# A change to a kernel

A Trainium2 kernel in raw Bass. Each change is traced through the code before it is run; then its result is given, and at the end why.

## The inputs

From the reference program:

~~~python
kernel_name = 'mk_adaln_d1_jaxref_r4_3e44fa'
_drawn_inputs = setup_inputs
def setup_inputs(seed: int=0):
    np.random.seed(seed)
    _w = jnp.asarray
    def _L0_attn_setup():
        import jax, jax.numpy as jnp
        import numpy as np
        DIM = 256
        HEADS = 16
        HEAD_DIM = DIM // HEADS
        ROPE_BASE = 500000.0
        SCALE = HEAD_DIM ** (-0.5)
        def _rope_cos_sin(T, dtype=jnp.float32):
            inv_freq = 1.0 / ROPE_BASE ** (jnp.arange(0, HEAD_DIM, 2, dtype=jnp.float32) / HEAD_DIM)
            t = jnp.arange(T, dtype=jnp.float32)
            freqs = t[:, None] * inv_freq[None, :]
            emb = jnp.concatenate([freqs, freqs], axis=-1)
            return (jnp.cos(emb).astype(dtype), jnp.sin(emb).astype(dtype))
        def _rotate_half(x):
            x1, x2 = jnp.split(x, 2, axis=-1)
            return jnp.concatenate([-x2, x1], axis=-1)
        def _apply_rope(x, cos, sin):
            return x * cos + _rotate_half(x) * sin
        key = jax.random.key(seed)
        k1, k2, k3 = jax.random.split(key, 3)
        B, T = (4, 1024)
        x = jax.random.normal(k1, (B, T, DIM), dtype=jnp.float32)
        W_qkv = jax.random.normal(k2, (DIM, 3 * DIM), dtype=jnp.float32) * DIM ** (-0.5)
        W_out = jax.random.normal(k3, (DIM, DIM), dtype=jnp.float32) * DIM ** (-0.5)
        return {'x': x, 'W_qkv': W_qkv, 'W_out': W_out}
    _L0_attn_in = _L0_attn_setup()
    def _L0_ffn_setup():
        import jax, jax.numpy as jnp
        import numpy as np
        E = 8
        K = 2
        CF = 1.25
        key = jax.random.key(seed)
        kx, kr, kg, ku, kd = jax.random.split(key, 5)
        D, F = (256, 1024)
        x = jax.random.normal(kx, (4, 512, D), dtype=jnp.float32)
        router_w = 0.02 * jax.random.normal(kr, (E, D), dtype=jnp.float32)
        wg = jax.random.normal(kg, (E, D, F), dtype=jnp.float32) / np.sqrt(D)
        wu = jax.random.normal(ku, (E, D, F), dtype=jnp.float32) / np.sqrt(D)
        wd = jax.random.normal(kd, (E, F, D), dtype=jnp.float32) / np.sqrt(F)
        return {'x': x, 'router_w': router_w, 'wg': wg, 'wu': wu, 'wd': wd}
    _L0_ffn_in = _L0_ffn_setup()
    _L0_c = _w((lambda *s: np.random.randn(*s).astype(np.float32) * 0.05)(2, 256))
    _L0_wmod = _w((lambda *s: np.random.randn(*s).astype(np.float32) * 0.05)(256, 6 * 256) * 256 ** (-0.5))
    _d = {'L0_attn_x': _L0_attn_in['x'], 'L0_attn_W_qkv': _L0_attn_in['W_qkv'], 'L0_attn_W_out': _L0_attn_in['W_out'], 'L0_ffn_router_w': _L0_ffn_in['router_w'], 'L0_ffn_wg': _L0_ffn_in['wg'], 'L0_ffn_wu': _L0_ffn_in['wu'], 'L0_ffn_wd': _L0_ffn_in['wd'], 'L0_c': _L0_c, 'L0_wmod': _L0_wmod}
    _x0 = _d['L0_attn_x']
    _d['L0_attn_x'] = jax.random.normal(jax.random.fold_in(jax.random.key(seed), 1), (2, 2048, 256), dtype=_x0.dtype)
    del _x0
    return _d
def setup_inputs(seed=0):
    import zlib
    import numpy as np
    out = dict(_drawn_inputs(seed))
    spreads = {}
    factors = {'L0_attn_W_qkv': 7.195, 'L0_attn_W_out': 6.558}
    for name, (base, spread) in spreads.items():
        noise = np.random.default_rng([zlib.crc32(name.encode()), seed]).standard_normal(out[name].shape)
        drawn = base * np.exp(spread * noise) if base else spread * noise
        out[name] = jnp.asarray(drawn.astype(out[name].dtype))
    for name, factor in factors.items():
        out[name] = (out[name] * factor).astype(out[name].dtype)
    return out
~~~

## The kernel

This version passes the check below. Parts that the changes do not touch are left out, as marked.

~~~python
from contextlib import ExitStack
import concourse.bass as bass
# ... lines 3 to 9 stand in the diff
AXY = mybir.AxisListType.XY
B, T, D = 2, 2048, 256
H, HD = 16, 16
HALF = HD // 2
N = B * T
NT = N // P
TB = NT // B
KC = D // P
HC = H // KC
E, TOPK, F = 8, 2, 1024
# ... lines 20 to 30 left out
LAG = TB + 2
GATE_STEP = 5
Q_SCALE = float(HD) ** -0.5
# ... lines 34 to 40 stand in the diff
NV = 2
# ... lines 42 to 47 left out
class Step:
    def __init__(self, k, j, rep):
        self.k, self.j, self.rep = k, j, rep
    def t(self, off):
        return self.k * 2 + (self.j + off)
    def par(self, off):
        return (self.j + off) % 2
    def half(self, off):
        return self.k + (self.j + off) // 2
def wait(eng, sem, value):
    if isinstance(value, int) and value <= 0:
        return
    assert isinstance(value, int) or bass.sinput_min_value(value) > 0
    eng.wait_ge(sem, value)
# ... lines 62 to 64 left out
def steps(eng, emit, segments):
    for lo, hi, looped in segments:
# ... lines 67 to 69 left out
                emit(Step(k, 1, lo + 1))
# ... lines 71 to 80 stand in the diff
    r = s.rep
    u = r - LAG
# ... lines 83 to 89 stand in the diff
    out_t = out_rows.rearrange("(n p) d -> n p d", p=P)
# ... lines 91 to 96 left out
    with ExitStack() as ctx:
        def sb(name, shape, dt=F32):
            return ctx.enter_context(nc.sbuf_tensor(name, shape, dt))
        def sem(name):
            return ctx.enter_context(nc.semaphore(name))
        bank = [ctx.enter_context(nc.psum_tensor(f"bank{i}", [P, 512], F32)) for i in range(8)]
        const_sb = sb("const_sb", [P, 3 * P + HC + E])
        ident = const_sb[:, 0:P]
# ... lines 105 to 112 left out
        before, zeros_b = sb("before", [P, P], BF16), sb("zeros_b", [P, P], BF16)
        ones_b = sb("ones_b", [P, P], BF16)
        ones_f = sb("ones_f", [P, P])
# ... lines 116 to 118 left out
        routerT = sb("routerT", [P, KC, E])
# ... lines 120 to 123 left out
        mod_row = sb("mod_row", [B, 4, D])
# ... lines 125 to 128 left out
        half_neg = sb("half_neg", [P, 1])
        iota_s = sb("iota_s", [P, P], BF16)
# ... lines 131 to 138 stand in the diff
        unit = sb("unit", [P, DIGITS])
# ... lines 140 to 161 left out
        def sa(name, shape, dt=F32):
            return own.enter_context(nc.sbuf_tensor(name, shape, dt))
# ... lines 164 to 176 left out
        rot = [sa(f"rot{i}", [P, 2 * D]) for i in range(2)]
        neg, feat = sa("neg", [P, 2 * D]), sa("feat", [P, 2 * D])
        vx = [sa(f"vx{i}", [P, KC, P + 1]) for i in range(2)]
        qT = [sa(f"qT{i}", [P, D]) for i in range(2)]
        kvb = [sa(f"kvb{b}", [P, KC, P + HC]) for b in range(B)]
        q_in = [sa(f"q_in{i}", [P, D]) for i in range(2)]
# ... lines 183 to 197 stand in the diff
        side = sb("side", [P, 2 * P], BF16)
        reset = sb("reset", [P, 2 * E, NT])
# ... lines 200 to 207 left out
        hid_l = [sb(f"hid_l{i}", [P, CAP], F32R) for i in range(2)]
# ... lines 209 to 221 stand in the diff
        def kept_at(j):
# ... lines 223 to 225 left out
        ld_c, ld_mod, ld_const, ld_w = sem("ld_c"), [sem(f"ld_mod{i}") for i in range(2)], sem("ld_const"), sem("ld_w")
# ... lines 227 to 233 stand in the diff
        tr_h, hT_d, qk_done, qkv_done, neg_d = (sem(n) for n in ("tr_h", "hT_d", "qk_done", "qkv_done", "neg_d"))
        hTh_d, hTl_d = sem("hTh_d"), sem("hTl_d")
        rope_m, rope_d, v_done, exp_d, feat_d = (sem(n) for n in ("rope_m", "rope_d", "v_done", "exp_d", "feat_d"))
        tr_q, qT_d, kv_d, kvb_d, kvb_link = (sem(n) for n in ("tr_q", "qT_d", "kv_d", "kvb_d", "kvb_link"))
        o_d, dmax, drec, att_d = sem("o_d"), sem("dmax"), sem("drec"), sem("att_d")
# ... lines 239 to 245 stand in the diff
        in_d, tn_d, ri_d = sem("in_d"), sem("tn_d"), sem("ri_d")
        band_d, diag_d, place_d, spot_d = (sem(n) for n in ("band_d", "diag_d", "place_d", "spot_d"))
        facts_d, look_d, idx_d = (sem(n) for n in ("facts_d", "look_d", "idx_d"))
        raw_a, raw_b, sp_h, sp_l = (sem(n) for n in ("raw_a", "raw_b", "sp_h", "sp_l"))
# ... lines 250 to 259 left out
        def _(sp):
# ... lines 261 to 276 left out
            def step(s):
                on = stages(s)
                if on["qload"]:
                    o = 1 - LAG
                    wait(sp, o_d, s.t(o - 1))
                    wait(sp, st_q[s.par(o)], (s.half(o) + 1) * 16)
                    sp.dma_start(q_in[s.par(o)][:, :], q_store[s.t(o)]).then_inc(ld_q[s.par(o)], 16)
                if on["xrload"]:
# ... lines 285 to 298 stand in the diff
                if on["xload"] and s.rep >= -2:
# ... lines 300 to 320 left out
                if 0 <= s.rep - (LAG + 1) < WEIGHT_LOADS:
                    part = s.rep - (LAG + 1)
                    load_weights(0, 0, raw_a, parts=(part,))
                    load_weights(0, FC // 2, raw_b, parts=(part,))
            steps(sp, step, ATT)
# ... lines 326 to 332 stand in the diff
            sp.wait_ge(trx_d, XG)
# ... lines 334 to 351 left out
        def _(pool):
            nc.gpsimd.memset(ones_f[:, :], 1.0).then_inc(plink_s, 1)
            pool.wait_ge(plink_s, 1)
            nc.gpsimd.affine_select(out=ident, in_=ones_f[:, :], compare_op=ALU.is_equal, fill=0.0, base=0,
                                    pattern=[[1, P]], channel_multiplier=-1).then_inc(id_d, 1)
# ... lines 357 to 360 left out
            for i in range(2):
                nc.gpsimd.memset(vx[i][:, :, P:P + 1], 1.0).then_inc(plink_s, 1)
            pool.wait_ge(plink_s, 6)
            nc.gpsimd.affine_select(out=before[:, :], in_=zeros_b[:, :], compare_op=ALU.is_gt, fill=-1.0, base=0,
# ... lines 365 to 371 stand in the diff
            nc.gpsimd.iota(vals[:, :, 0], pattern=[[0, NT]], base=0, channel_multiplier=1,
                           allow_small_or_imprecise_dtypes=True).then_inc(plink_s, 1)
            nc.gpsimd.iota(vals[:, :, 1], pattern=[[P, NT]], base=0, channel_multiplier=0,
                           allow_small_or_imprecise_dtypes=True).then_inc(plink_s, 1)
# ... lines 376 to 384 left out
            def step(s):
# ... lines 386 to 399 left out
                if on["trh"] and spared(s):
                    wait(pool, hTh_d, s.t(2))
                    nc.gpsimd.tensor_tensor(hT_l[s.par(1)][:, :, :], hT[:, :, :], hT_h[s.par(1)][:, :, :].bitcast(F32),
                                            ALU.subtract).then_inc(hTl_d, 1)
                if on["scale2"]:
# ... lines 405 to 413 stand in the diff
                    if s.rep + o == 0:
                        pool.wait_ge(ld_all, 3 * B * 16)
                    wait(pool, norm2, s.t(o + 1))
                    wait(pool, h2_d, s.t(o))
# ... lines 418 to 424 stand in the diff
                    wait(pool, rope_m, s.t(1))
                    wait(pool, feat_d, s.t(-1))
# ... lines 427 to 437 stand in the diff
                        out=xg[par][:, a, :], out_offset=None, in_=h2_rows,
                        in_offset=bass.IndirectOffsetOnAxis(ap=g_idx[par][:, a:a + 1], axis=0))\
                        .then_inc(ga_d[next(g for g, t in enumerate(ROW_GROUPS) if a in t)], 16)
            def scatter(e, par):
                wait_apart(pool, sc_d, e * CT * 16 + 16, apart)
                for a in range(CT):
                    wait_apart(pool, ym_d, e * CT + a + 1, apart)
                    nc.gpsimd.indirect_dma_start(
                        out=out_rows, out_offset=bass.IndirectOffsetOnAxis(ap=s_idx[par][:, a:a + 1], axis=0),
# ... lines 447 to 453 stand in the diff
            gather(0, 0)
# ... lines 455 to 467 left out
        def _(act):
# ... lines 469 to 472 left out
            act.wait_ge(ld_c, 16)
# ... lines 474 to 482 stand in the diff
                if s.rep < 2:
                    act.wait_ge(plink_s, 6)
                nc.scalar.copy(vx[s.par(0)][:, :, 0:P], v_ps.rearrange("p (c n) -> p c n", c=KC)).then_inc(v_done, 1)
            def step(s):
# ... lines 487 to 492 left out
                if on["trh"]:
# ... lines 494 to 498 left out
                    for k in range(KC):
                        ins = nc.scalar.activation(hT[:, k, :], hT_ps[:, k, :], ACT.Identity,
                                                   bias=mod_col[:, 0, k, b:b + 1], scale=mod_col[:, 1, k, b:b + 1])
                    ins.then_inc(hT_d, 1)
                if on["norm"] and on["att"]:
                    wait(act, scale1, s.t(3))
                    wait(act, tr_h, s.t(2))
                    nc.scalar.activation(hn[:, :], x_in[s.par(2)][:, :], ACT.Identity, bias=sh1[:, :],
                                         scale=rs1[:, :]).then_inc(norm1, 1)
# ... lines 508 to 518 left out
                if on["feat"]:
                    wait(act, rope_d, s.t(0))
                    wait(act, feat_d, s.t(-1))
                    nc.scalar.activation(neg[:, :], rot[s.par(-1)][:, :], ACT.Relu, scale=-1.0).then_inc(neg_d, 1)
                if on["qkv"] and not on["att"]:
# ... lines 524 to 530 stand in the diff
                    wait(act, y_d, s.t(o))
# ... lines 532 to 556 stand in the diff
# ... lines 557 to 615 left out
        def _(dve):
            chain = [0]
            def link(ins):
                chain[0] += 1
                ins.then_inc(link_s, 1)
                dve.wait_ge(link_s, chain[0])
# ... lines 622 to 630 left out
            def w_low(i):
                sl = slice(i * D, (i + 1) * D)
                dve.wait_ge(act_pre, 2 + i)
                return V.tensor_tensor(wqkv_l[:, :, sl], wqkv_sb[:, :, sl], wqkv_h[:, :, sl].bitcast(F32), ALU.subtract)
            def mod_rows(part):
                g_ps = (row_ps[0][:, 0:D], row_ps[1][:, D:])
# ... lines 637 to 644 stand in the diff
                    return
                i = (part - 1) % 2
# ... lines 647 to 652 left out
                if part == 7:
                    link(V.tensor_scalar(gate_mag[:, :, :], gate_mag[:, :, :], GATE_MIN, None, ALU.max))
# ... lines 655 to 660 stand in the diff
                                mod_all[:, b, 0, :].unsqueeze(1).to_broadcast([P, KC, D]), ALU.mult).then_inc(dve_pre, 1)
# ... lines 662 to 671 left out
            def variance2(s, o):
                variance(st2, mv2, bn2, ag2, s.t(o + 1))
                wait(dve, scale2, s.t(o - 1))
                finish_stats(mv2, nm2[s.par(o)], ve2[s.par(o)], ag2, stat2, s.t(o + 1))
# ... lines 676 to 712 stand in the diff
                    dve.wait_ge(act_pre, 2)
# ... lines 714 to 754 left out
                if s.rep == -1:
                    w_low(2).then_inc(dve_pre, 1)
                if on["feat"]:
# ... lines 758 to 790 stand in the diff
                        link(RED(fold[:, :], ident.rearrange("p (q r) -> p r q", q=Q), AX, ALU.add))
                    V.tensor_copy(same_r[:, :].rearrange("p (q r) -> p q r", q=Q),
# ... lines 793 to 798 stand in the diff
                    b = s.rep // TB - 1
                    dve.wait_ge(kv_d, s.rep - 1)
                    V.tensor_tensor(kvb[b][:, :, 0:P], kv_ps[:, :, 0:P],
                                    blk[:, 0:P].unsqueeze(1).to_broadcast([P, KC, P]), ALU.mult)
# ... lines 803 to 809 stand in the diff
            V.tensor_copy(val[:, :], valI[:, :]).then_inc(val_d, 1)
            dve.wait_ge(val_d, 1)
            def count_round(n):
                limits = first_cand[:, n // HIGH, :] if n in (0, HIGH) else cand[:, :]
                for d in range(2):
                    ins = V.tensor_scalar(hit[:, d, :], val[:, :], limits[:, d:d + 1], 0.0, ALU.is_ge,
# ... lines 816 to 847 left out
            def place_masks(part):
                lo, hi = PLACES[part]
                tb = thr_b[:, lo:hi].unsqueeze(1).to_broadcast([P, NT, hi - lo])
                for k, op in enumerate((ALU.is_gt, ALU.is_equal)):
                    ins = TT(mask2[:, k, lo:hi, :].rearrange("p e n -> p n e"), wgt[:, :, lo:hi], tb, op)
# ... lines 853 to 1052 left out
        def _(pe):
            MM = nc.tensor.matmul
            TR = nc.tensor.transpose
# ... lines 1056 to 1070 left out
            def product(out, x, w, cols):
                n = 0
                for k in range(KC):
                    for j, i in ((0, 0), (0, 1), (1, 0)):
                        ins = MM(out, x[j][:, k, :], w[i][:, k, cols], start=n == 0, stop=n == 3 * KC - 1)
                        n += 1
                return ins
            def mod_rows(i):
                pe.wait_ge(ld_rest, 64)
                for k in range(KC):
                    at = 2 * D + i * 2 * D
                    last = MM(row_ps[i], cT[:, k, :], wmod_sb[:, k, at:at + 2 * D], start=k == 0, stop=k == KC - 1)
                if i == 1:
# ... lines 1084 to 1089 stand in the diff
                    wait(pe, norm1, s.t(2))
# ... lines 1091 to 1102 left out
                if on["kv"]:
                    wait(pe, feat_d, s.t(-1))
                    wait(pe, qT_d, s.t(-2))
                    if on["trh"]:
                        wait(pe, hT_d, s.t(2))
                    for k in range(KC):
                        last = TR(qT_ps[:, k * P:(k + 1) * P], feat[:, k * P:(k + 1) * P], ident[:, :])
                    last.then_inc(tr_q, 1)
                if on["qkv"]:
                    wait(pe, v_done, s.t(0))
                    if s.rep == 0:
                        pe.wait_ge(dve_pre, 5)
                    product(v_ps, (hT_h[s.par(0)], hT_l[s.par(0)]), (wqkv_h, wqkv_l), slice(2 * D, 3 * D))\
                        .then_inc(qkv_done, 1)
                if on["kv"]:
# ... lines 1118 to 1124 left out
                    for k in range(KC):
                        last = MM(kv_ps[:, k, :], feat[:, D + k * P:D + (k + 1) * P], vx[s.par(-2)][:, k, :],
                                  start=False, stop=False, skip_group_check=True)
# ... lines 1128 to 1133 stand in the diff
                    if alone(s):
                        wait(pe, oT_d, s.t(o))
                    else:
                        wait(pe, x2_d, s.t(o))
# ... lines 1138 to 1140 left out
                if on["att"]:
                    o = -LAG
                    b = (s.rep + o) // TB
                    if s.rep == LAG:
                        pe.wait_ge(dve_pre, 6)
                    if s.rep in (LAG, NT + 2):
# ... lines 1147 to 1164 stand in the diff
                    wait(pe, oT_d, s.t(o + 1))
                    if (s.rep + o) % TB == 0:
                        pe.wait_ge(dve_pre, 7 + b)
                    if alone(s):
                        wait(pe, x2_d, s.t(o))
# ... lines 1170 to 1188 stand in the diff
            last.then_inc(r_pe, 1)
            for n in range(DIGITS):
# ... lines 1191 to 1194 left out
                MM(bank[1][:, 2:3], same_n[:, :], cnt_a[:, :], start=False, stop=False, skip_group_check=True)
# ... lines 1196 to 1204 stand in the diff
                    cols = slice(k * (hi - lo) * NT, (k + 1) * (hi - lo) * NT)
# ... lines 1206 to 1220 left out
            def transpose_x(e, par, g, first=False):
# ... lines 1222 to 1226 left out
                for k in range(KC):
                    for j, a in enumerate(tiles):
                        at = (k * len(tiles) + j) * P
                        last = TR(bank[(0, 1, 7)[g] if first else 7][:, at:at + P], xg[par][:, a, k * P:(k + 1) * P], ident[:, :])
# ... lines 1231 to 1237 stand in the diff
            def gate_up(e, par, f, first=False):
# ... lines 1239 to 1386 left out
~~~

## The check

Each version is built for the chip and then run in the instruction-level simulator with its race detector on. The run must end, and the outputs must be finite and agree with the reference within bounds. A version can fail by a data race, a semaphore race, a deadlock, NaN or inf, wrong values, a read of memory that it has not written, or a refusal by the build. The simulator fills memory that was never written with NaN and refuses most reads of bytes that still belong to an earlier tile.

## Change 1, to the kernel above

~~~diff
--- before.py
+++ after.py
@@ -3,7 +3,7 @@
 from concourse import mybir
 P = 128
 F32, F32R = mybir.dt.float32, mybir.dt.float32r
-BF16, I32 = mybir.dt.bfloat16, mybir.dt.int32
+BF16, I32, U32 = mybir.dt.bfloat16, mybir.dt.int32, mybir.dt.uint32
 ALU = mybir.AluOpType
 ACT = mybir.ActivationFunctionType
 AX = mybir.AxisListType.X
@@ -34,7 +34,8 @@
 LN_EPS, DEN_EPS, TOPW_EPS, GATE_MIN = 1e-5, 1e-6, 1e-6, 0.25
 TOP_BIT = 29
 PLACES = ((0, 1), (1, E))
-EARLY = NT - 6
+GROUPS = ((0, TB), (TB, NT - 8), (NT - 8, NT))
+CHOICE = 9
 DIGITS = (TOP_BIT + 1) // 2
 HIGH = 8
 LOW_BITS = 2 * (DIGITS - HIGH)
@@ -71,10 +72,12 @@
         else:
             for s in range(lo, hi):
                 emit(Step(s // 2, s % 2, s))
-ATT = [(-3, TB + 8, False), (TB + 8, NT - 4, True),
-       (NT - 4, NT + 6, False), (NT + 6, NT + TB, True), (NT + TB, NT + TB + 7, False)]
+ATT = [(-3, NT + TB + 7, False)]
 def spared(s):
     return 2 <= s.rep < TB
+FIRST_CHOICE = NT + 6
+SECOND_CHOICE = NT + LAG - 5
+EX_STEPS = (FIRST_CHOICE, SECOND_CHOICE)
 def alone(s):
     return s.rep >= NT + 6
 def stages(s):
@@ -83,7 +86,7 @@
     on = lambda t: 0 <= t < NT
     return dict(xload=on(r + 4), stats=on(r + 3), norm=on(r + 2), trh=on(r + 1), qkv=on(r), feat=on(r - 1), kv=on(r - 2), qstore=on(r - 3),
                 qload=on(u + 1), xrload=on(u), att=on(u), proj=on(u - 1), scale2=on(u - 2), second=on(u - 3),
-                trh2=on(u - 4), logit=on(u - 5))
+                trx2=on(u - 2), logit=on(u - 3), h2st=on(u - 4))
 def build_program(nc, x, w_qkv, w_out, router, wg, wu, wd, c, wmod, rope, consts, out):
     xt = x.rearrange("b (n p) d -> (b n) p d", p=P)
     out_rows = out.rearrange("b t d -> (b t) d")
@@ -131,8 +134,12 @@
         warm = sb("warm", [1, 1])
         ahead = sb("ahead", [1, 1])
         logits = sb("logits", [P, NT, E])
-        small = [sb(f"small{i}", [P, NT]) for i in range(8)]
-        rev = sb("rev", [P, E])
+        rs2 = sb("rs2", [P, NT])
+        col_r = sb("col_r", [P, KC, 2 * B, E])
+        router_c, router_0 = sb("router_c", [P, KC, B * E]), sb("router_0", [P, B * E])
+        ranked, place_of = sb("ranked", [P, NT, E]), sb("place_of", [P, NT, E], U32)
+        total, den, pair_w = sb("total", [P, NT]), sb("den", [P, NT]), sb("pair_w", [P, NT, 2])
+        e_id = sb("e_id", [P, E], U32)
         wgt = sb("wgt", [P, NT, E])
         cand, below = sb("cand", [P, 3]), sb("below", [P, 3])
         won, beats = sb("won", [P, 1]), sb("beats", [P, 3])
@@ -183,15 +190,16 @@
         den_m, den_r = sa("den_m", [P, KC, HC]), sa("den_r", [P, KC, HC])
         att, attT = sa("att", [P, D]), sa("attT", [P, D])
         x_re = [sa(f"x_re{i}", [P, D]) for i in range(2)]
-        x2 = [sa(f"x2_{i}", [P, D]) for i in range(2)]
+        x2 = [sa(f"x2_{i}", [P, D]) for i in range(3)]
         st2, mv2 = sa("st2", [P, 6]), sa("mv2", [P, 2])
         nm2, ve2 = ([sa(f"{n}_{i}", [P, 1]) for i in range(2)] for n in ("nm2", "ve2"))
-        rs2, sh2 = sa("rs2", [P, 1]), sa("sh2", [P, 1])
+        sh2 = sa("sh2", [P, 1])
         xn2, xm2 = [sa(f"xn2_{i}", [P, D]) for i in range(2)], sa("xm2", [P, D])
         h2 = [sa(f"h2_{i}", [P, D]) for i in range(2)]
-        h2T = sa("h2T", [P, D])
+        x2T = sa("x2T", [P, D])
         own.close()
-        big = [sb(f"big{i}", [P, NT, E]) for i in range(8)]
+        over, ex = sb("over", [P, NT, E]), sb("ex", [P, NT, E])
+        pair = sb("pair", [P, NT, 2, E])
         valI, val = sb("valI", [P, 2 * P], I32), sb("val", [P, 2 * P])
         restI, rest_v = sb("restI", [P, 2 * P], I32), sb("rest_v", [P, 2 * P])
         hit = sb("hit", [P, 2, 2 * P], BF16)
@@ -209,13 +217,16 @@
         yo = sb("yo", [P, CT, D])
         qk_ps = bank[0][:, :]
         v_ps = bank[1][:, 0:D]
-        h2T_ps = bank[6][:, 0:D]
+        x2T_ps = bank[6][:, 0:D]
+        colr_ps = bank[6][:, P:P + KC * 2 * B].rearrange("p (k j) -> p k j", k=KC)
+        sumr_ps = bank[6][:, 2 * P:2 * P + 2 * B * E]
         o_ps = bank[2][:, 0:KC * (P + HC)].rearrange("p (c n) -> p c n", c=KC)
-        lg_ps = [bank[6][:, D:D + E], bank[4][:, 0:E]]
+        def lg_ps(s, t):
+            return bank[t % 2][:, 0:E] if alone(s) else bank[2][:, KC * (P + HC):KC * (P + HC) + E]
         kv_ps = bank[3][:, 0:KC * (P + 1)].rearrange("p (c n) -> p c n", c=KC)
         hT_ps = bank[4][:, 0:D].rearrange("p (c n) -> p c n", c=KC)
         qT_ps = bank[4][:, D:2 * D]
-        ex = bank[5][:, :]
+        exf = bank[5][:, :]
         oT_ps = [bank[7][:, 0:D], bank[5][:, 0:D]]
         y_ps = bank[7][:, D:2 * D]
         row_ps = (bank[2][0:B, :], bank[7][0:B, :])
@@ -227,7 +238,8 @@
         id_d, ld_wv, ld_blk, ld_rope = sem("id_d"), sem("ld_wv"), sem("ld_blk"), sem("ld_rope")
         ld_rest, st_mod, ld_ga, ld_all = sem("ld_rest"), sem("st_mod"), sem("ld_ga"), sem("ld_all")
         ld_x, ld_q, ld_xr = ([sem(f"{n}{i}") for i in range(2)] for n in ("ld_x", "ld_q", "ld_xr"))
-        st_q, st_x2, st_h2 = ([sem(f"{n}{i}") for i in range(2)] for n in ("st_q", "st_x2", "st_h2"))
+        st_q, st_h2 = ([sem(f"{n}{i}") for i in range(2)] for n in ("st_q", "st_h2"))
+        st_x2 = [sem(f"st_x2{i}") for i in range(3)]
         pe_pre, act_pre, dve_pre, pool_pre = sem("pe_pre"), sem("act_pre"), sem("dve_pre"), sem("pool_pre")
         link_s, plink_s = sem("link_s"), sem("plink_s")
         bn1, ag1, stat1, pow1, scale1, norm1 = (sem(n) for n in ("bn1", "ag1", "stat1", "pow1", "scale1", "norm1"))
@@ -239,7 +251,9 @@
         tr_o, oT_d, y_d, x2_d = sem("tr_o"), sem("oT_d"), sem("y_d"), sem("x2_d")
         bn2, ag2, stat2, pow2, scale2 = (sem(n) for n in ("bn2", "ag2", "stat2", "pow2", "scale2"))
         norm2, pm2, h2_d = sem("norm2"), sem("pm2"), sem("h2_d")
-        tr_h2, h2T_d, lg_d, lgc = sem("tr_h2"), sem("h2T_d"), sem("lg_d"), sem("lgc")
+        tr_x2, x2T_d, lg_d, lgc = sem("tr_x2"), sem("x2T_d"), sem("lg_d"), sem("lgc")
+        max_d, pick_d, choice_d, ex_d = sem("max_d"), sem("pick_d"), sem("choice_d"), sem("ex_d")
+        row_d, colr_d, colr_z, sumr_d, router_d = (sem(n) for n in ("row_d", "colr_d", "colr_z", "sumr_d", "router_d"))
         r_dve, r_act, r_pe = sem("r_dve"), sem("r_act"), sem("r_pe")
         cnt_d, cnta_d, tot_d, won_d, cand_d, val_d = (sem(n) for n in ("cnt_d", "cnta_d", "tot_d", "won_d", "cand_d", "val_d"))
         pre_d = sem("pre_d")
@@ -285,14 +299,15 @@
                     o = -LAG
                     wait(sp, x2_d, s.t(o - 1))
                     sp.dma_start(x_re[s.par(o)][:, :], xt[s.t(o)]).then_inc(ld_xr[s.par(o)], 16)
-                if on["trh2"]:
+                if on["h2st"]:
                     o = -LAG - 4
                     wait(sp, h2_d, s.t(o + 1))
                     sp.dma_start(h2_t[s.t(o)], h2[s.par(o)][:, :]).then_inc(st_h2[s.par(o)], 16)
                 if on["scale2"]:
                     o = -LAG - 2
                     wait(sp, x2_d, s.t(o + 1))
-                    sp.dma_start(out_t[s.t(o)], x2[s.par(o)][:, :]).then_inc(st_x2[s.par(o)], 16)
+                    t = s.t(o)
+                    sp.dma_start(out_t[t], x2[t % 3][:, :]).then_inc(st_x2[t % 3], 16)
                 if on["qstore"]:
                     wait(sp, qT_d, s.t(-2))
                     sp.dma_start(q_store[s.t(-3)], qT[s.par(-3)][:, :]).then_inc(st_q[s.par(-3)], 16)
@@ -326,7 +341,7 @@
             sp.wait_ge(ld_all, 3 * B * 16)
             for b in range(B):
                 sp.dma_start(gate_t[b], mod_all[:, b, 3, :].unsqueeze(1).to_broadcast([P, TB, D])).then_inc(st_gate, 16)
-            sp.wait_ge(r_dve, 2)
+            sp.wait_ge(r_dve, 3)
             sp.dma_start(w_t, wgt[:, :, :]).then_inc(st_w, 16)
             sp.wait_ge(sp_h, 4)
             sp.wait_ge(sp_l, 4)
@@ -365,7 +380,7 @@
                                     pattern=[[1, P]], channel_multiplier=-1).then_inc(plink_s, 1)
             nc.gpsimd.iota(iota_s[:, :], pattern=[[1, P]], base=0, channel_multiplier=0,
                            allow_small_or_imprecise_dtypes=True).then_inc(plink_s, 1)
-            nc.gpsimd.iota(rev[:, :], pattern=[[-1, E]], base=E, channel_multiplier=0,
+            nc.gpsimd.iota(e_id[:, :], pattern=[[1, E]], base=0, channel_multiplier=0,
                            allow_small_or_imprecise_dtypes=True).then_inc(plink_s, 1)
             nc.gpsimd.iota(block_id[:, :], pattern=[[1, BLOCKS]], base=0, channel_multiplier=0,
                            allow_small_or_imprecise_dtypes=True).then_inc(plink_s, 1)
@@ -405,9 +420,10 @@
                     o = -LAG - 2
                     wait(pool, stat2, s.t(o + 1))
                     wait(pool, norm2, s.t(o))
-                    nc.gpsimd.tensor_tensor(rs2[:, :], ve2[s.par(o)][:, :], half_neg[:, :], ALU.pow).then_inc(pow2, 1)
+                    r = rs2[:, s.t(o):s.t(o) + 1]
+                    nc.gpsimd.tensor_tensor(r, ve2[s.par(o)][:, :], half_neg[:, :], ALU.pow).then_inc(pow2, 1)
                     pool.wait_ge(pow2, s.t(o + 1))
-                    nc.gpsimd.tensor_tensor(sh2[:, :], nm2[s.par(o)][:, :], rs2[:, :], ALU.mult).then_inc(scale2, 1)
+                    nc.gpsimd.tensor_tensor(sh2[:, :], nm2[s.par(o)][:, :], r, ALU.mult).then_inc(scale2, 1)
                 if on["second"]:
                     o = -LAG - 3
                     b = (s.rep + o) // TB
@@ -418,7 +434,6 @@
                     nc.gpsimd.tensor_tensor(xm2[:, :], xn2[s.par(o)][:, :], mod_all[:, b, 2, :], ALU.mult).then_inc(pm2, 1)
                     pool.wait_ge(pm2, s.t(o + 1))
                     wait(pool, st_h2[s.par(o)], s.half(o) * 16)
-                    wait(pool, tr_h2, s.t(o - 1))
                     nc.gpsimd.tensor_tensor(h2[s.par(o)][:, :], xm2[:, :], mod_all[:, b, 1, :], ALU.add)\
                         .then_inc(h2_d, 1)
                 if on["qkv"]:
@@ -427,11 +442,12 @@
                     nc.gpsimd.tensor_tensor(rot[s.par(0)][:, :], rot_a[:, :], rot_b[:, :], ALU.add).then_inc(rope_d, 1)
                 if s.rep == 2:
                     pool.dma_start(pad[:, :], rope[0:1, 0:HALF]).then_inc(sc_d, 16)
+                if s.rep == 4:
+                    pool.wait_ge(pe_pre, 3)
+                    nc.gpsimd.memset(reset[:, :, :], 1.0).then_inc(plink_s, 1)
+                    pool.wait_ge(plink_s, 14)
+                    nc.gpsimd.memset(reset[:, :, 0:1], 0.0).then_inc(plink_s, 1)
             steps(pool, step, ATT)
-            pool.wait_ge(lgc, NT)
-            nc.gpsimd.memset(reset[:, :, :], 1.0).then_inc(plink_s, 1)
-            pool.wait_ge(plink_s, 14)
-            nc.gpsimd.memset(reset[:, :, 0:1], 0.0).then_inc(plink_s, 1)
             def gather(e, par):
                 for a in range(CT):
                     nc.gpsimd.indirect_dma_start(
@@ -447,7 +463,8 @@
                         in_=yo[:, a, :], in_offset=None, compute_op=ALU.add).then_inc(sc_d, 16)
             for i in range(2):
                 pool.wait_ge(st_h2[i], NT // 2 * 16)
-                pool.wait_ge(st_x2[i], NT // 2 * 16)
+            for i in range(3):
+                pool.wait_ge(st_x2[i], len(range(i, NT, 3)) * 16)
             pool.wait_ge(st_gate, B * 16)
             pool.wait_ge(st_w, 16)
             pool.wait_ge(idx_d, 1)
@@ -474,9 +491,10 @@
             nc.scalar.activation(c_act[:, :], c_sb[:, :], ACT.Silu).then_inc(act_pre, 1)
             act.wait_ge(plink_s, 2)
             nc.scalar.activation(warm[:, :], half_neg[0:1, :], ACT.Exp)
-            def exp_logits(lo, hi):
-                act.wait_ge(r_act, 2 if hi == NT else 1)
-                nc.scalar.activation(big[1][:, lo:hi, :], big[0][:, lo:hi, :], ACT.Exp).then_inc(act_pre, 1)
+            def exp_logits(g):
+                lo, hi = GROUPS[g]
+                act.wait_ge(r_act, g + 1)
+                nc.scalar.activation(ex[:, lo:hi, :], over[:, lo:hi, :], ACT.Exp).then_inc(ex_d, 1)
             def copy_v(s):
                 wait(act, qkv_done, s.t(1))
                 wait(act, kv_d, s.t(-1))
@@ -524,7 +542,7 @@
                     copy_v(s)
                 if on["feat"]:
                     wait(act, neg_d, s.t(0))
-                    nc.scalar.activation(ex, neg[:, :], ACT.Exp, scale=-1.0).then_inc(exp_d, 1)
+                    nc.scalar.activation(exf, neg[:, :], ACT.Exp, scale=-1.0).then_inc(exp_d, 1)
                 if on["proj"]:
                     o = -LAG - 1
                     wait(act, tr_o, s.t(o + 1))
@@ -532,25 +550,27 @@
                     nc.scalar.copy(attT[:, :], oT_ps[alone(s)]).then_inc(oT_d, 1)
                 if on["qkv"] and on["att"]:
                     copy_v(s)
-                if on["logit"]:
-                    o = -LAG - 5
-                    wait(act, lg_d, s.t(o + 1))
-                    nc.scalar.copy(logits[:, s.t(o), :], lg_ps[alone(s)]).then_inc(lgc, 1)
+                def copy_x2(o):
+                    wait(act, tr_x2, s.t(o + 1))
+                    wait(act, lg_d, s.t(o))
+                    nc.scalar.copy(x2T[:, :], x2T_ps).then_inc(x2T_d, 1)
+                if on["trx2"] and alone(s):
+                    copy_x2(-LAG - 2)
                 if on["scale2"]:
                     o = -LAG - 2
+                    t = s.t(o)
                     wait(act, scale2, s.t(o + 1))
                     wait(act, pm2, s.t(o - 1))
-                    nc.scalar.activation(xn2[s.par(o)][:, :], x2[s.par(o)][:, :], ACT.Identity, bias=sh2[:, :], scale=rs2[:, :])\
+                    nc.scalar.activation(xn2[s.par(o)][:, :], x2[t % 3][:, :], ACT.Identity, bias=sh2[:, :], scale=rs2[:, t:t + 1])\
                         .then_inc(norm2, 1)
-                if on["trh2"]:
-                    o = -LAG - 4
-                    wait(act, tr_h2, s.t(o + 1))
-                    wait(act, lg_d, s.t(o))
-                    nc.scalar.copy(h2T[:, :], h2T_ps).then_inc(h2T_d, 1)
-                if s.rep == NT + LAG + 1:
-                    exp_logits(0, EARLY)
+                if on["trx2"] and not alone(s):
+                    copy_x2(-LAG - 2)
+                if s.rep == EX_STEPS[0]:
+                    exp_logits(0)
+                if s.rep == EX_STEPS[1]:
+                    exp_logits(1)
             steps(act, step, ATT)
-            exp_logits(EARLY, NT)
+            exp_logits(2)
             nc.scalar.activation(ahead[:, :], half_neg[0:1, :], ACT.Silu)
             for n in range(DIGITS):
                 act.wait_ge(val_d, 1 if n < HIGH else 2)
@@ -637,8 +657,8 @@
                 if part == 0:
                     dve.wait_ge(pe_pre, 3)
                     V.tensor_copy(routerT[:, :, :], bank[6][:, 0:KC * E].rearrange("p (c e) -> p c e", c=KC))
-                    V.tensor_copy(mod_row[:, 1, :], row_ps[0][:, D:])
-                    V.tensor_scalar(mod_row[:, 2, :], row_ps[1][:, 0:D], 1.0, None, ALU.add)
+                    V.tensor_copy(mod_row[:, 1, :], row_ps[0][:, D:]).then_inc(row_d, 1)
+                    V.tensor_scalar(mod_row[:, 2, :], row_ps[1][:, 0:D], 1.0, None, ALU.add).then_inc(row_d, 1)
                     dve.wait_ge(ld_blk, 16)
                     V.tensor_copy(same_e[:, :], same_f)
                     V.tensor_scalar(same_n[:, :], same_f, -0.5, None, ALU.mult)
@@ -655,6 +675,16 @@
                 if part == 8:
                     V.scalar_tensor_tensor(mod_row[:, 0:4:3, :], gate_sgn[:, :, :], -1.0, gate_mag[:, :, :],
                                            ALU.add, ALU.mult).then_inc(dve_pre, 1)
+            def router_products():
+                dve.wait_ge(colr_d, 1)
+                V.tensor_tensor(col_r[:, :, :, :], routerT[:, :, :].unsqueeze(2).to_broadcast([P, KC, 2 * B, E]),
+                                colr_ps.unsqueeze(3).to_broadcast([P, KC, 2 * B, E]), ALU.mult).then_inc(colr_z, 1)
+            def router_centred():
+                dve.wait_ge(sumr_d, 1)
+                V.scalar_tensor_tensor(router_c[:, :, :], sumr_ps[:, 0:B * E].unsqueeze(1).to_broadcast([P, KC, B * E]), -1.0 / D,
+                                       col_r[:, :, 0:B, :].rearrange("p k j e -> p k (j e)"), ALU.mult, ALU.add)\
+                    .then_inc(router_d, 1)
+                V.tensor_copy(router_0[:, :], sumr_ps[:, B * E:]).then_inc(router_d, 1)
             def gate_wout(b):
                 dve.wait_ge(ld_ga, B * 16)
                 V.tensor_tensor(wout_g[b][:, :, :], wout_sb[:, :, :],
@@ -676,37 +706,55 @@
             def between(s):
                 return stages(s)["qkv"] and stages(s)["scale2"]
             TT, RED = V.tensor_tensor, V.tensor_reduce
-            def choose(lo, hi):
+            def finish_logits(s):
+                t = s.t(-LAG - 3)
+                b = t // TB
+                dve.wait_ge(lg_d, t + 1)
+                dve.wait_ge(pow2, t + 1)
+                V.scalar_tensor_tensor(logits[:, t, :], lg_ps(s, t), rs2[:, t:t + 1], router_0[:, b * E:(b + 1) * E],
+                                       ALU.mult, ALU.add).then_inc(lgc, 1)
+            def pick_values(t):
+                dve.wait_ge(lgc, t + 1)
+                V.max(ranked[:, t, :], logits[:, t, :]).then_inc(max_d, 1)
+            def pick_places(t):
+                dve.wait_ge(max_d, t + 1)
+                V.max_index(place_of[:, t, :], ranked[:, t, :], logits[:, t, :]).then_inc(pick_d, 1)
+            def choice(g, part):
+                lo, hi = GROUPS[g]
                 n = hi - lo
-                b8 = lambda a: a.unsqueeze(2).to_broadcast([P, n, E])
-                rev_b = rev[:, :].unsqueeze(1).to_broadcast([P, n, E])
-                X = [t[:, lo:hi, :] for t in big]
-                Y = [t[:, lo:hi] for t in small]
-                part = 1 if hi == NT else 0
-                dve.wait_ge(lgc, hi)
-                lg = logits[:, lo:hi, :]
-                top, first, total, second, den, w1 = Y[0:6]
-                diff, ex, exw, hot1, hot2, q, rest, hot = X
-                link(RED(top, lg, AX, ALU.max))
-                TT(diff, lg, b8(top), ALU.subtract).then_inc(r_act, 1)
-                link(TT(q, lg, b8(top), ALU.is_equal))
-                link(TT(q, q, rev_b, ALU.mult))
-                link(RED(first, q, AX, ALU.max))
-                link(TT(hot1, q, b8(first), ALU.is_equal))
-                dve.wait_ge(act_pre, 5 + part)
-                link(V.scalar_tensor_tensor(rest, hot1, -2.0, ex, ALU.mult, ALU.add))
-                RED(total, ex, AX, ALU.add)
-                link(RED(second, rest, AX, ALU.max))
-                V.scalar_tensor_tensor(den, total, TOPW_EPS, second, ALU.mult, ALU.add)
-                link(TT(q, rest, b8(second), ALU.is_equal))
-                V.tensor_scalar(den, den, 1.0, None, ALU.add)
-                link(TT(q, q, rev_b, ALU.mult))
-                V.reciprocal(w1, den)
-                link(RED(first, q, AX, ALU.max))
-                TT(exw, ex, b8(w1), ALU.mult)
-                link(TT(hot2, q, b8(first), ALU.is_equal))
-                link(TT(hot, hot1, hot2, ALU.add))
-                TT(wgt[:, lo:hi, :], hot, exw, ALU.mult).then_inc(r_dve, 1)
+                done = g * (CHOICE - 2) + part - 1
+                best, second, ws = ranked[:, lo:hi, :], ex[:, lo:hi, 1], pair_w[:, lo:hi, :]
+                if part == 0:
+                    dve.wait_ge(pick_d, hi)
+                    TT(over[:, lo:hi, :], best, best[:, :, 0:1].to_broadcast([P, n, E]), ALU.subtract).then_inc(r_act, 1)
+                if part == 1:
+                    dve.wait_ge(pick_d, hi)
+                    dve.wait_ge(plink_s, 13)
+                    ins = TT(pair[:, lo:hi, :, :], place_of[:, lo:hi, 0:2].unsqueeze(3).to_broadcast([P, n, 2, E]),
+                             e_id[:, :].unsqueeze(1).unsqueeze(1).to_broadcast([P, n, 2, E]), ALU.is_equal)
+                if part == 2:
+                    dve.wait_ge(ex_d, g + 1)
+                    ins = RED(total[:, lo:hi], ex[:, lo:hi, :], AX, ALU.add)
+                if part == 3:
+                    dve.wait_ge(choice_d, done)
+                    ins = V.scalar_tensor_tensor(den[:, lo:hi], total[:, lo:hi], TOPW_EPS, second, ALU.mult, ALU.add)
+                if part == 4:
+                    dve.wait_ge(choice_d, done)
+                    ins = V.tensor_scalar(den[:, lo:hi], den[:, lo:hi], 1.0, None, ALU.add)
+                if part == 5:
+                    dve.wait_ge(choice_d, done)
+                    ins = V.reciprocal(ws[:, :, 0], den[:, lo:hi])
+                if part == 6:
+                    dve.wait_ge(choice_d, done)
+                    ins = TT(ws[:, :, 1], ws[:, :, 0], second, ALU.mult)
+                if part == 7:
+                    dve.wait_ge(choice_d, done)
+                    ins = TT(pair[:, lo:hi, :, :], pair[:, lo:hi, :, :], ws.unsqueeze(3).to_broadcast([P, n, 2, E]), ALU.mult)
+                if part == 8:
+                    dve.wait_ge(choice_d, done)
+                    TT(wgt[:, lo:hi, :], pair[:, lo:hi, 0, :], pair[:, lo:hi, 1, :], ALU.add).then_inc(r_dve, 1)
+                if 0 < part < 8:
+                    ins.then_inc(choice_d, 1)
             def step(s):
                 on = stages(s)
                 if s.rep == -1:
@@ -758,33 +806,48 @@
                     wait(dve, exp_d, s.t(0))
                     wait(dve, tr_q, s.t(-1))
                     wait(dve, kv_d, s.t(-1))
-                    V.scalar_tensor_tensor(feat[:, :], rot[s.par(-1)][:, :], 0.0, ex, ALU.max, ALU.add).then_inc(feat_d, 1)
+                    V.scalar_tensor_tensor(feat[:, :], rot[s.par(-1)][:, :], 0.0, exf, ALU.max, ALU.add).then_inc(feat_d, 1)
                 if on["att"]:
                     o = -LAG
                     wait(dve, o_d, s.t(o + 1))
                     V.tensor_scalar(den_m[:, :, :], o_ps[:, :, P:], DEN_EPS, None, ALU.max).then_inc(dmax, 1)
+                    if on["logit"]:
+                        finish_logits(s)
                     dve.wait_ge(dmax, s.t(o + 1))
                     V.reciprocal(den_r[:, :, :], den_m[:, :, :]).then_inc(drec, 1)
+                    if on["logit"]:
+                        pick_values(s.t(o - 3))
+                    if SECOND_CHOICE < s.rep < SECOND_CHOICE + 5:
+                        choice(1, 2 * (s.rep - SECOND_CHOICE) - 1)
                     dve.wait_ge(drec, s.t(o + 1))
                     wait(dve, tr_o, s.t(o))
                     V.tensor_tensor(att[:, :].rearrange("p (c h d) -> p c h d", c=KC, d=HD),
                                     o_ps[:, :, 0:P].rearrange("p c (h d) -> p c h d", d=HD),
                                     den_r[:, :, :].unsqueeze(3).to_broadcast([P, KC, HC, HD]), ALU.mult)\
                         .then_inc(att_d, 1)
+                    if on["logit"]:
+                        pick_places(s.t(o - 3))
                 if on["proj"]:
                     o = -LAG - 1
+                    t = s.t(o)
                     wait(dve, y_d, s.t(o + 1))
                     wait(dve, ld_xr[s.par(o)], (s.half(o) + 1) * 16)
-                    wait(dve, st_x2[s.par(o)], s.half(o) * 16)
-                    wait(dve, norm2, s.t(o - 1))
-                    V.tensor_tensor(x2[s.par(o)][:, :], y_ps, x_re[s.par(o)][:, :], ALU.add).then_inc(x2_d, 1)
+                    wait(dve, st_x2[t % 3], t // 3 * 16)
+                    wait(dve, norm2, s.t(o - 2))
+                    wait(dve, tr_x2, s.t(o - 2))
+                    V.tensor_tensor(x2[t % 3][:, :], y_ps, x_re[s.par(o)][:, :], ALU.add).then_inc(x2_d, 1)
                     dve.wait_ge(x2_d, s.t(o + 1))
-                    V.bn_stats(st2[:, :], x2[s.par(o)][:, :]).then_inc(bn2, 1)
+                    V.bn_stats(st2[:, :], x2[t % 3][:, :]).then_inc(bn2, 1)
                     if not between(Step(s.k, s.j, s.rep + 1)):
                         variance2(s, o)
-                if s.rep == NT + LAG:
-                    dve.wait_ge(plink_s, 13)
-                    choose(0, EARLY)
+                if on["logit"] and not on["att"]:
+                    finish_logits(s)
+                    pick_values(s.t(-LAG - 3))
+                    pick_places(s.t(-LAG - 3))
+                if 0 <= s.rep - FIRST_CHOICE < CHOICE:
+                    choice(0, s.rep - FIRST_CHOICE)
+                if SECOND_CHOICE <= s.rep < SECOND_CHOICE + 5:
+                    choice(1, 2 * (s.rep - SECOND_CHOICE))
                 if s.rep == NT + 5:
                     with nc.allow_low_precision(reason="zeros and ones"):
                         RED(own_q[:, :], ident.rearrange("p (q r) -> p q r", q=Q), AX, ALU.add)
@@ -793,6 +856,10 @@
                                   fold[:, :].unsqueeze(1).to_broadcast([P, Q, ROWS]))
                 if s.rep == 3:
                     mod_rows(0)
+                if s.rep == 4:
+                    router_products()
+                if s.rep == 5:
+                    router_centred()
                 if GATE_STEP <= s.rep < GATE_STEP + 8:
                     mod_rows(s.rep - GATE_STEP + 1)
                 if s.rep in (TB + 1, NT + 1):
@@ -803,7 +870,15 @@
                     V.tensor_tensor(kvb[b][:, :, P:], kv_ps[:, :, P:P + 1].to_broadcast([P, KC, HC]),
                                     blk[:, P:].unsqueeze(1).to_broadcast([P, KC, HC]), ALU.mult).then_inc(kvb_d, 1)
             steps(dve, step, ATT)
-            choose(EARLY, NT)
+            choice(2, 0)
+            choice(2, 1)
+            choice(2, 2)
+            choice(2, 3)
+            choice(2, 4)
+            choice(2, 5)
+            choice(2, 6)
+            choice(2, 7)
+            choice(2, 8)
             dve.wait_ge(r_pe, 1)
             bits = bank[0][:, 0:2 * P].bitcast(I32)
             link(V.tensor_scalar(valI[:, :], bits, LOW_BITS, None, ALU.arith_shift_right))
@@ -1084,6 +1159,26 @@
                     for k in range(KC):
                         last = TR(bank[6][:, k * E:(k + 1) * E], router_sb[:, k * P:(k + 1) * P], ident[0:E, 0:E])
                     last.then_inc(pe_pre, 1)
+            def router_columns():
+                pe.wait_ge(row_d, 2)
+                for k in range(KC):
+                    for i in range(2):
+                        last = TR(colr_ps[:, k, i * B:(i + 1) * B], mod_row[0:B, 2 - i, k * P:(k + 1) * P], ident[0:B, 0:B])
+                last.then_inc(colr_d, 1)
+            def router_sums():
+                pe.wait_ge(colr_z, 1)
+                for k in range(KC):
+                    last = MM(sumr_ps, ones_f[:, :], col_r[:, k, :, :].rearrange("p j e -> p (j e)"), start=k == 0, stop=k == KC - 1)
+                last.then_inc(sumr_d, 1)
+            def logit_product(s):
+                t = s.t(-LAG - 3)
+                b = t // TB
+                wait(pe, x2T_d, t + 1)
+                wait(pe, lgc, t - 1 if alone(s) else t)
+                for k in range(KC):
+                    last = MM(lg_ps(s, t), x2T[:, k * P:(k + 1) * P], router_c[:, k, b * E:(b + 1) * E],
+                              start=k == 0, stop=k == KC - 1)
+                last.then_inc(lg_d, 1)
             def step(s):
                 on = stages(s)
                 if on["trh"]:
@@ -1128,6 +1223,10 @@
                     last.then_inc(kv_d, 1)
                 if s.rep in (2, 3):
                     mod_rows(s.rep - 2)
+                if s.rep == 4:
+                    router_columns()
+                if s.rep == 5:
+                    router_sums()
                 if on["proj"]:
                     o = -LAG - 1
                     wait(pe, att_d, s.t(o + 1))
@@ -1147,18 +1246,14 @@
                         pe.wait_ge(kvb_d, b + 1)
                     wait(pe, ld_q[s.par(o)], (s.half(o) + 1) * 16)
                     wait(pe, att_d, s.t(o))
+                    if on["logit"] and not alone(s):
+                        logit_product(s)
                     for k in range(KC):
                         last = MM(o_ps[:, k, :], q_in[s.par(o)][:, k * P:(k + 1) * P], kvb[b][:, k, :],
                                   start=True, stop=True)
                     last.then_inc(o_d, 1)
-                if on["logit"]:
-                    o = -LAG - 5
-                    wait(pe, h2T_d, s.t(o + 1))
-                    if alone(s):
-                        wait(pe, lgc, s.t(o))
-                    for k in range(KC):
-                        last = MM(lg_ps[alone(s)], h2T[:, k * P:(k + 1) * P], routerT[:, k, :], start=k == 0, stop=k == KC - 1)
-                    last.then_inc(lg_d, 1)
+                if on["logit"] and alone(s):
+                    logit_product(s)
                 if on["proj"]:
                     o = -LAG - 1
                     b = (s.rep + o) // TB
@@ -1170,19 +1265,18 @@
                     for k in range(KC):
                         last = MM(y_ps, attT[:, k * P:(k + 1) * P], wout_g[b][:, k, :], start=k == 0, stop=k == KC - 1)
                     last.then_inc(y_d, 1)
-                if on["trh2"]:
-                    o = -LAG - 4
-                    if s.rep + o == 0:
-                        pe.wait_ge(dve_pre, 6)
-                    wait(pe, h2_d, s.t(o + 1))
-                    wait(pe, h2T_d, s.t(o))
-                    if on["logit"] and s.rep <= NT + 6:
-                        wait(pe, lgc, s.t(o if not alone(s) else o - 1))
+                if on["trx2"]:
+                    o = -LAG - 2
+                    t = s.t(o)
+                    if t == 0:
+                        pe.wait_ge(router_d, 2)
+                    wait(pe, x2_d, s.t(o + 1))
+                    wait(pe, x2T_d, s.t(o))
                     for k in range(KC):
-                        last = TR(h2T_ps[:, k * P:(k + 1) * P], h2[s.par(o)][:, k * P:(k + 1) * P], ident[:, :])
-                    last.then_inc(tr_h2, 1)
+                        last = TR(x2T_ps[:, k * P:(k + 1) * P], x2[t % 3][:, k * P:(k + 1) * P], ident[:, :])
+                    last.then_inc(tr_x2, 1)
             steps(pe, step, ATT)
-            pe.wait_ge(r_dve, 2)
+            pe.wait_ge(r_dve, 3)
             flat = wgt[:, :, :].rearrange("p n e -> p (n e)")
             for k in range(2):
                 last = TR(bank[0][:, k * P:(k + 1) * P], flat[:, k * P:(k + 1) * P], ident[:, :])
@@ -1196,9 +1290,9 @@
                 pe.wait_ge(cnt_d, n + 1)
                 MM(bank[1][:, 0:2], same_e[:, :], cnt[:, :], start=False, stop=True, skip_group_check=True)\
                     .then_inc(tot_d, 1)
-            pe.wait_ge(r_dve, 3)
+            pe.wait_ge(r_dve, 4)
             MM(bank[2][:, 0:E], ones_f[:, :], thr_sel[:, :], start=True, stop=True).then_inc(r_pe, 1)
-            pe.wait_ge(r_dve, 4)
+            pe.wait_ge(r_dve, 5)
             def count_masks(part):
                 lo, hi = PLACES[part]
                 for k in range(2):
@@ -1231,7 +1325,7 @@
                 last.then_inc(trx_d, 1)
             look(0)
             place(0)
-            pe.wait_ge(r_dve, 5)
+            pe.wait_ge(r_dve, 6)
             count_masks(1)
             for g in range(XG - 1):
                 transpose_x(0, 0, g, first=True)
~~~

### Trace

**Step 1. Hunks in order.**
- U32 is added. EARLY becomes GROUPS (0,16),(16,24),(24,32), with CHOICE = 9. With NT=32, TB=16, LAG=18, the new constants are FIRST_CHOICE 38 and SECOND_CHOICE 45.
- ATT becomes one unrolled segment, reps -3..54.
- Stages: trx2 = u-2, logit = u-3, h2st = u-4.
- SBUF: rs2 has a column per tile. New are col_r, router_c/router_0, ranked, place_of, total, den, pair_w, e_id. x2 has three slots. `big` becomes over, ex and pair, allocated after `own.close()`.
- PSUM: x2T_ps, colr_ps and sumr_ps in bank 6; lg_ps in bank 2 columns 272:280, or banks 0/1 when alone.
- Semaphores: st_x2[3], tr_x2, x2T_d, max_d, pick_d, choice_d, ex_d, row_d, colr_d, colr_z, sumr_d, router_d.
- SP, Pool, Act, DVE and PE code follow these. The `reset` memset moves to rep 4, and r_dve counts rise by one.

**Step 2. Algebra of the new logits.** Is the product of raw x2 with router_c equal to the old one? h2 = (x-mean)·rs·scale + shift. The logit is rs·Σx(scale·r − S/D) + Σshift·r, with S = Σ scale·r. `mod_row[0:B, 2 - i, ...]` puts scale+1 at j=0,1 and shift at j=2,3. The ones_f product sums 256 features over two k. sumr columns 0:16 give S and 16:32 give the shift term. `finish_logits` multiplies by rs2 and adds router_0[b*E:]. Pool's h2 uses mod_all rows 2 and 1 the same way. All operands are fp32, so the values agree to rounding.

**Step 3. Router preparation, bank 6.** DVE rep 3 reads columns 0:16 (routerT), then increments row_d twice. PE rep 4 waits row_d 2 before writing 128:136, so DVE has left the bank. DVE rep 4 waits colr_d 1 and increments colr_z. PE rep 5 waits colr_z 1 before sumr at 256:288. DVE waits sumr_d 1, then gives router_d 1 and 2. The first transpose (rep 20, t=0) waits router_d 2. Each same-engine read-after-write (routerT, col_r, router_0) passes through a semaphore round trip. `start` clears bits, not data, and colr has been consumed anyway. Each DVE instruction has one PSUM tensor input. PE rep 4 needs only the end of DVE rep 3, so there is no cycle.

**Step 4. x2 with three slots.** For t=0,1,2 all reuse waits are zero or less. For t=3 (rep 22): st_x2[0] ≥ 16, norm2 ≥ 1, tr_x2 ≥ 1, covering tile 0's store, activation and transpose. For t=31: slot 1, st_x2 ≥ 160 (ten earlier tiles), norm2 and tr_x2 ≥ 29, covering tile 28. Final Pool waits are 11, 11 and 10 stores: 32 in all. Removing Pool's tr_h2 wait leaves h2 with only the store as reader, and `st_h2` covers it.

**Step 5. x2T path and deadlock.** At rep r PE does logit(r-21) and later the transpose of r-20. Act's copy of r-20 waits tr_x2 and lg_d ≥ r-20, which is the product just issued. The next PE transpose waits x2T_d. At rep 30, PE's o product stands behind logit(9), needing Act's copy from rep 29. That copy follows norm2 of tile 9, fed by Pool and by variance2 at DVE rep 29. Every edge points to an earlier rep or an earlier place. In alone steps Act copies before scale2, which needs x2_d from the rep before.

**Step 6. lg_ps and bank collisions.** PE writes bank 2 columns 272:280 after `wait(pe, att_d, s.t(o))`, and the previous DVE finish precedes that att in queue order. DVE's new reads follow o_d, which follows the logit product. The later o start flags clear bits without erasing lg data. At rep 38, t=17 uses bank 1 with lgc ≥ 16; at rep 39 bank 0 with lgc ≥ 17. Bank t%2 was last read for t-2, needing lgc ≥ t-1, the value waited. The qkv uses of these banks ended by about rep 32, and feat_d/v_done order them. Later bank 1 counting uses columns 0:3 with start=False. The last logit product sets bits on 0:8, as v_ps did on 0:256. The seeding lines are left out.

**Step 7. Ranking.** `V.max` sees eight fp32 values, giving eight sorted; `V.max_index` gives uint32 places. lgc and max_d separate the dependent instructions. place_of and e_id are both uint32, small and exactly converted. e_id takes rev's place in the iota sequence, and part 1 keeps `plink_s, 13`. pair has three free dims, like the passing att product. w1 = 1/(1+second+eps·total) and w2 = w1·second match the old weights.

**Step 8. choice counts.** Group 0 runs reps 38..46; pick_d ≥ 16 is met from rep 36. Parts 1..7 bring choice_d to 7. Group 1 part 0 is at rep 45, needing pick_d 24 (tile 23, rep 44). At rep 46 part (1,1) raises choice_d to 8 before (0,8) waits for 7. Is that ambiguous? All increments come from one in-order engine, so the seventh is still (0,7). Part 3 of group 1 waits 9, equal to (1,1) and (1,2). Group 2 waits up to 21 after (2,7). Act at ends of reps 38 and 45 waits r_act 1 and 2, issued by DVE at the ends of the same reps. DVE waits ex_d 1 at rep 40 and ex_d 2 at rep 46. r_dve is 1, 2, 3, then 4, 5, 6, as the shown waits expect. exp no longer increments act_pre; no printed wait asks more than 4 now.

**Step 9. Early reset.** Is `reset` memory free at rep 4? It is allocated after own.close(), so it may share bytes with attention buffers. Its offset there is over 1024 + ex 1024 + pair 2048 + valI, val, restI, rest_v 4096 + hit 1024 + side 512 = 9728, ending at 11776. The guard is `pe_pre, 3`, the end of the mod products. wmod_sb holds 2·1536·4 = 12288 bytes per partition. If it opens the own region, reset fits inside it, and PE's last read is what the guard covers. The opening `sa` lines are left out, so this stays open, though `big` shrinking by 4 KiB makes the numbers fit. plink counts remain 14 and 15. The same overlay holds over/ex/pair at rep 38, much later.

**Step 10. Space and other overlays.** Permanent growth is about 2 KiB, own grows about 1 KiB, and the later region's start shrinks 4 KiB. The total cannot be formed. Buffers after reset move relative to own; whether the weight loads from rep 19 target them is not shown.

**Step 11. Weighing.** No printed wait is unmet and no bank is shared without order. The riskiest new access is the rep 4 memset of `reset`; `pool.wait_ge(pe_pre, 3)` is the line meant to close it, depending on unseen placement. If the placement is otherwise, a data race would come first. The forecast is a pass.

Verdict before the run: it passes the check (chance of passing: 77 in 100).

### Result

The version passed the check. It also gave the right result on a Trainium2 chip.

## Why change 1 passed

A near version failed with a data race:

~~~text
PsumBankConflict: PSUM bank conflict (core 0): DVE READ(bank1) and the earlier Activation READ(bank1) both use PSUM bank 1, partitions 0-31, and nothing orders them: the earlier instruction is Activation instruction #171 and engine DVE is only synchronized with Activation instructions through #169.
Prior Instruction I-2058 : ACT TensorCopy wait:S[kv_d]>=20 out=[dt.float32@vx1_set:[[258, 128], [129, 2], [1, 128]]] in=[dt.float32@bank1_set:[[512, 128], [1, 256]]]  update:S[v_done]++1
[cut]
~~~

From that version to this one (the hunks that bear on the fault; 2 others are left out):

~~~diff
--- before.py
+++ after.py
@@ -223,5 +223,5 @@
         o_ps = bank[2][:, 0:KC * (P + HC)].rearrange("p (c n) -> p c n", c=KC)
         def lg_ps(s, t):
-            return bank[t % 2][:, 0:E] if alone(s) else bank[1][:, D:D + E]
+            return bank[t % 2][:, 0:E] if alone(s) else bank[2][:, KC * (P + HC):KC * (P + HC) + E]
         kv_ps = bank[3][:, 0:KC * (P + 1)].rearrange("p (c n) -> p c n", c=KC)
         hT_ps = bank[4][:, 0:D].rearrange("p (c n) -> p c n", c=KC)
@@ -712,6 +712,4 @@
                 dve.wait_ge(lg_d, t + 1)
                 dve.wait_ge(pow2, t + 1)
-                if stages(s)["qkv"]:
-                    dve.wait_ge(qkv_done, s.rep + 1)
                 V.scalar_tensor_tensor(logits[:, t, :], lg_ps(s, t), rs2[:, t:t + 1], router_0[:, b * E:(b + 1) * E],
                                        ALU.mult, ALU.add).then_inc(lgc, 1)
@@ -1206,8 +1204,4 @@
                         last = TR(qT_ps[:, k * P:(k + 1) * P], feat[:, k * P:(k + 1) * P], ident[:, :])
                     last.then_inc(tr_q, 1)
-                if on["logit"] and not alone(s):
-                    if on["qkv"]:
-                        wait(pe, v_done, s.t(0))
-                    logit_product(s)
                 if on["qkv"]:
                     wait(pe, v_done, s.t(0))
@@ -1253,4 +1247,6 @@
                     wait(pe, ld_q[s.par(o)], (s.half(o) + 1) * 16)
                     wait(pe, att_d, s.t(o))
+                    if on["logit"] and not alone(s):
+                        logit_product(s)
                     for k in range(KC):
                         last = MM(o_ps[:, k, :], q_in[s.par(o)][:, k * P:(k + 1) * P], kvb[b][:, k, :],
~~~

The easiest place to break is where the per-tile logits sit in PSUM while attention still runs. `lg_ps` puts them in bank 2, at columns 272:280 beside `o_ps`. In the printed code only PE and DVE use that bank at this stage. `wait(pe, att_d, s.t(o))` stands before `logit_product(s)`, so PE writes only after the previous step's `att`, and `finish_logits` precedes `att` in the DVE queue. DVE's read follows `wait(dve, o_d, s.t(o + 1))`, and the `o_ps` product is issued after the logit product. Both directions are therefore ordered.

The near version used `bank[1][:, D:D + E]`, next to `v_ps`, which Activation copies out. Its `dve.wait_ge(qkv_done, s.rep + 1)` proves that PE wrote v, not that Activation finished reading it. The message names that pair: the Activation copy into `vx1` with `S[kv_d]>=20`, which is rep 21, the first logit step, against a DVE read of bank 1. Disjoint columns do not help. The rule comes from the message, and the Trainium skill's PSUM page agrees: two engines in one bank and quadrant collide, reads included. From rep 38 `alone(s)` moves the logits to banks 0 and 1, after the last qkv step, rep 31.

The trace in hindsight. The forecast was right. Step 6 decided it: it closed the PE and DVE order in bank 2 with the `att_d` wait and the `o_d` wait. It did not ask whether Activation also reads the chosen bank, the very fault of the near version, so the real risk was closed only in part. The recounts hold: 272:280, 9728 and 11776 bytes, 160 for slot 1, and `choice_d` 7, 9 and 21. Steps 9 and 10 rested on left-out allocations, and step 9's placement of `wmod_sb` was a guess. The pass shows that the early `reset` memset met no unordered access in the simulator and that the space sufficed; it does not show where `wmod_sb` lies. Step 6's unseen seeding gave no wrong value.

To carry over. When a small PSUM result is moved into spare columns of a bank already in use, list every engine that reads or writes that bank in the same steps. Check that in each cross-engine pair whose earlier access is a read, the later access is ordered after that read's completion, not only after the writer's.
